# A change to a kernel

A Trainium2 kernel in raw Bass. Each change is traced through the code before it is run; then its result is given, and at the end why.

## The inputs

The reference program's inputs, by name, type and shape:

~~~text
x: float32 [2, 1024, 256]
ctx_1024: float32 [2, 154, 256]
mask_Bx1xSxS2_ik1: int32 [2, 1, 1024, 154]
L0_attn_Wq: float32 [16, 256, 64]
L0_attn_Wk: float32 [16, 256, 64]
L0_attn_Wv: float32 [16, 256, 64]
L0_attn_bq: float32 [16, 64]
L0_attn_bk: float32 [16, 64]
L0_attn_bv: float32 [16, 64]
L0_attn_Wo: float32 [1024, 256]
L0_attn_bo: float32 [256]
L0_xattn_W_out: float32 [256, 256]
L0_xattn_b_out: float32 [256]
L0_ffn_shared_w1: float32 [256, 1024]
L0_ffn_shared_b1: float32 [1024]
L0_ffn_shared_w2: float32 [1024, 256]
L0_ffn_shared_b2: float32 [256]
L0_ffn_router_w: float32 [256, 8]
L0_ffn_router_b: float32 [8]
L0_ffn_exp_w1: float32 [8, 256, 1024]
L0_ffn_exp_b1: float32 [8, 1024]
L0_ffn_exp_w2: float32 [8, 1024, 256]
L0_ffn_exp_b2: float32 [8, 256]
~~~

## The kernel

This version passes the check below. Parts that the changes do not touch are left out, as marked.

~~~python
from contextlib import ExitStack
import numpy as np
import concourse.bass as bass
from concourse import mybir
F32 = mybir.dt.float32
BF16 = mybir.dt.bfloat16
I32 = mybir.dt.int32
U32 = mybir.dt.uint32
ALU = mybir.AluOpType
ACT = mybir.ActivationFunctionType
AX = mybir.AxisListType
ds = bass.ds
P = 128
EPS = 1e-5
MASKED = -1e30
CROSS_MASKED = -1e20
class Chain:
    def __init__(self, eng, sem):
        self.eng, self.sem, self.base, self.k, self.turn, self.per = eng, sem, 0, 0, 0, 0
    def loop(self, turn, per):
        self.base += self.k
        self.turn, self.per, self.k = turn, per, 0
    def end(self, turns):
        assert self.k == self.per, (self.k, self.per)
        self.base += turns * self.per
        self.turn, self.per, self.k = 0, 0, 0
    def __call__(self, ins):
        self.k += 1
        ins.then_inc(self.sem, 1)
        self.eng.wait_ge(self.sem, self.turn * self.per + (self.base + self.k))
def decoder_layer(nc, x, ctx, mask, wq, wk, wv, bq, bk, bv, wo, bo, w_out, b_out,
                  sw1, sb1, sw2, sb2, rw, rb, ew1, eb1, ew2, eb2, out):
    NB, S, D = x.shape
    H, _, DH = wq.shape
    K2 = ctx.shape[1]
    F = sw1.shape[1]
    NE = rw.shape[1]
    T = NB * S
    NT = T // P
    TB = S // P
    C = D // P
    NP = H // 2
    HD = H * DH
    J = HD // P
    FJ = F // P
    CD = D // H
    HC = P // CD
    KR = K2 - P
    RS = 32
    V1 = CD + 1
    BLK = 256
    TT = BLK // P
    NSH = T // BLK
    MAX_BLOCKS = 2 * T // BLK + NE
    assert DH * 2 == P and TB == 8 and C == 2 and 0 < KR <= RS and MAX_BLOCKS % 2 == 0 and HC == 8
    with ExitStack() as stack:
        def sb(name, shape, dt=F32):
            return stack.enter_context(nc.sbuf_tensor(name, shape, dt))
        def sem(name):
            return stack.enter_context(nc.semaphore(name))
        x_sb = sb("x_sb", [P, NT, D])
        xT = sb("xT", [P, C, T])
# ... lines 63 to 90 left out
        def region(*shape, dt=F32):
            words = int(np.prod(shape))
            a = arena[:, place[0]:place[0] + words]
            place[0] += words
            assert place[0] <= arena.shape[1], place[0]
            if dt is not F32:
                a = a.bitcast(dt)
            names = "abcd"[:len(shape)]
            if len(shape) > 1:
                a = a.rearrange(f"p ({' '.join(names)}) -> p {' '.join(names)}",
                                **{n: s for n, s in zip(names, shape)})
            return a
# ... lines 103 to 118 left out
        UH = 4
        NQ = H // UH
# ... lines 121 to 139 left out
        REST = 320
        place[0] = 0
        w1 = [region(C, F) for _ in range(2)]
        w2 = [region(FJ, D) for _ in range(2)]
        hT = region(FJ, BLK)
        xb = [region(TT, D) for _ in range(2)]
        xbT = [region(C, BLK) for _ in range(2)]
        b1 = [region(FJ) for _ in range(2)]
        b2 = [region(D) for _ in range(2)]
        yb = [region(TT, D) for _ in range(2)]
        y_got = [w[0].rearrange("p a b -> p (a b)").rearrange("p (n d) -> p n d", d=D) for w in (w1, w2)]
        route = sb("route", [P, 12, NT, NE])
        hot1, hot2, eq, cand, masked, shifted, expd, both, pos, picked, jm8, pos2 = [
            route[:, i] for i in range(12)]
# ... lines 154 to 166 left out
        xs = nc.dram_tensor("x_sorted", [MAX_BLOCKS * BLK, D], F32, kind="Internal").ap()
        ys = nc.dram_tensor("y_sorted", [MAX_BLOCKS * BLK, D], F32, kind="Internal").ap()
        sc = stack.enter_context(nc.psum_tensor("sc", [P, 4 * 512], F32))
        tp = [stack.enter_context(nc.psum_tensor(f"tp{i}", [P, 512], F32)) for i in range(2)]
        acc = [stack.enter_context(nc.psum_tensor(f"acc{i}", [P, 512], F32)) for i in range(2)]
        def pair(name):
            return [sem(name + "_even"), sem(name + "_odd")]
        pool_step, vector_step = sem("pool_step"), sem("vector_step")
# ... lines 175 to 178 left out
        xn_ready, xn_turned, xT_ready = pair("xn_ready"), pair("xn_turned"), pair("xT_ready")
        w_pair_in, proj_done, q_taken, k_taken, v_taken = [sem(n) for n in (
            "w_pair_in", "proj_done", "q_taken", "k_taken", "v_taken")]
        turned, turned_taken = pair("turned"), pair("turned_taken")
        scores_done, max_done, exp_done, pv_done, o_taken = [sem(n) for n in (
            "scores_done", "max_done", "exp_done", "pv_done", "o_taken")]
        o_staged, mask_staged, mask_ready = pair("o_staged"), pair("mask_staged"), pair("mask_ready")
        o_turned, o_turned_dve, o_turned_act, y_done = [pair(n) for n in (
            "o_turned", "o_turned_dve", "o_turned_act", "y_done")]
        var_done, rstd2_done = pair("var_done"), pair("rstd2_done")
        xn2_ready, xn2_turned, xn2_taken = [pair(n) for n in ("xn2_ready", "xn2_turned", "xn2_taken")]
        energy_done, shifted_done, cexp_done, p_turned, pm_taken, pr_taken, cpv_done = [pair(n) for n in (
            "energy_done", "shifted_done", "cexp_done", "p_turned", "pm_taken", "pr_taken", "cpv_done")]
        o2_ready, o2_turned, o2_taken, y2_done, x3_stored, logits_done, logits_taken = [pair(n) for n in (
            "o2_ready", "o2_turned", "o2_taken", "y2_done", "x3_stored", "logits_done", "logits_taken")]
# ... lines 194 to 196 left out
        h_done, gelu_done, ffn_done, ffn_taken = [sem(n) for n in ("h_done", "gelu_done", "ffn_done", "ffn_taken")]
        yb_taken, y_stored, gathered, final_done, out_stored = (
            pair("yb_taken"), pair("y_stored"), pair("gathered"), sem("final_done"), sem("out_stored"))
        xf = x.rearrange("b (t p) d -> p (b t) d", p=P)
        of = out.rearrange("b (t p) d -> p (b t) d", p=P)
        STEPS = 2 * TB
        TURNS = NB * NP
# ... lines 204 to 206 left out
        FILLS = fills[-1][0]
# ... lines 208 to 210 left out
        def _(sp):
            sp.dma_start(x_sb[:, 0:NT // 2, :], xf[:, 0:NT // 2, :]).then_inc(x_in, 16)
            sp.dma_start(x_sb[:, NT // 2:NT, :], xf[:, NT // 2:NT, :]).then_inc(x_in, 16)
            for b in range(NB):
                sp.dma_start(ctx_in[:, b, 0, :], ctx[b, 0:P, :]).then_inc(small_in, 16)
                sp.dma_start(ctx_in[0:KR, b, 1, :], ctx[b, P:K2, :]).then_inc(small_in, 16)
            for k, w in enumerate((bq, bk, bv)):
                sp.dma_start(bias_in[k * NP:(k + 1) * NP, :], w.rearrange("(p h) d -> p (h d)", h=2)).then_inc(small_in, 16)
            sp.dma_start(b1_in[0:NE * FJ, :], eb1.rearrange("e (j p) -> (e j) p", p=P)).then_inc(small_in, 16)
            sp.dma_start(b1_in[NE * FJ:(NE + 1) * FJ, :], sb1.rearrange("(j p) -> j p", p=P)).then_inc(small_in, 16)
            sp.dma_start(wout_in, w_out.rearrange("(c p) d -> p c d", p=P)).then_inc(small_in, 16)
            with sp.Fori(0, NB) as b:
                with sp.Fori(0, NP) as p:
                    sp.wait_ge(proj_done, (b * NP + p) * 3)
                    for k, w in enumerate((wq, wk, wv)):
                        for c in range(C):
                            sp.dma_start(w_pair[:, k, c, :].rearrange("e (h d) -> e h d", h=2),
                                         w[ds(2 * p, 2), c * P:(c + 1) * P, :].rearrange("h e d -> e h d")
                                         ).then_inc(w_pair_in, 16)
            sp.wait_ge(o_taken, TURNS * STEPS)
            with sp.Fori(0, NB) as b:
                with sp.Fori(0, TB // 2) as j:
                    jj = b * (TB // 2) + j
                    for u in range(2):
                        sp.wait_ge(o_turned[u], jj)
                        sp.dma_start(o_tile[u], o_all[:, ds(jj * 2 + u, 1), :].rearrange("p a n -> p (a n)")
                                     ).then_inc(o_staged[u], 16)
                        sp.wait_ge(mask_ready[u], jj)
                        sp.dma_start(mask_in[u], mask[ds(b, 1), 0, ds((j * 2 + u) * P, P), :]
                                     .rearrange("a p k -> (a p) k")).then_inc(mask_staged[u], 16)
            for u in range(2):
                sp.wait_ge(logits_taken[u], NT // 2)
                sp.wait_ge(x3_stored[u], NT // 2)
            sp.dma_start(w1[1], sw1.rearrange("(c p) f -> p c f", p=P)).then_inc(sw_in, 16)
            sp.dma_start(w2[1], sw2.rearrange("(c p) f -> p c f", p=P)).then_inc(sw_in, 16)
            sp.wait_ge(experts_ready, 1)
            with sp.Fori(0, MAX_BLOCKS // 2) as j:
                for u in range(2):
                    n = j * 2 + u
                    if u == 1:
                        sp.wait_ge(ffn_taken, NSH)
                    sp.wait_ge(yb_taken[u], j)
                    e = sp.value_load(block_expert[0:1, ds(n, 1)], min_val=0, max_val=NE - 1)
                    sp.dma_start(w1[u], ew1[ds(e, 1)].rearrange("a (c p) f -> p (a c) f", p=P)).then_inc(blk_in[u], 16)
                    sp.dma_start(w2[u], ew2[ds(e, 1)].rearrange("a (c p) f -> p (a c) f", p=P)).then_inc(blk_in[u], 16)
                    sp.dma_start(b1[u], b1T[:, ds(e * FJ, FJ)]).then_inc(blk_in[u], 16)
                    sp.dma_start(b2[u], eb2[ds(e, 1), :].rearrange("a d -> (a d)").partition_broadcast(P)
                                 ).then_inc(blk_in[u], 16)
                    sp.wait_ge(scattered, 16 * 2 * NT)
                    sp.dma_start(xb[u], xs[ds(n * BLK, BLK), :].rearrange("(t p) d -> p t d", p=P)
                                 ).then_inc(blk_in[u], 16)
            with sp.Fori(0, NT) as t:
                sp.wait_ge(final_done, t + 1)
                sp.dma_start(of[:, ds(t, 1), :], x_sb[:, ds(t, 1), :]).then_inc(out_stored, 16)
            sp.wait_ge(out_stored, 16 * NT)
        @block.gpsimd
        def _(pool):
            step = Chain(pool, pool_step)
            step(pool.memset(ident[:], 0.0))
            step(pool.affine_select(out=ident[:], in_=ident[:], compare_op=ALU.not_equal, fill=1.0, base=0,
                                    pattern=[[-1, P]], channel_multiplier=1))
            step(pool.tensor_copy(identb[:], ident[:]))
# ... lines 273 to 306 left out
            pool.wait_ge(stats_done, 1)
            step(pool.tensor_scalar(rstd[:], mean_var[:, :, 1], EPS, None, ALU.add))
            pool.tensor_tensor(rstd[:], rstd[:], power[:], ALU.pow).then_inc(rstd_done, 1)
            for n in range(MAX_BLOCKS * TT):
                pool.dma_start(xs[n * P:(n + 1) * P, :], zero_rows[:]).then_inc(xs_zero, 16)
            pool.wait_ge(o_taken, TURNS * STEPS)
            for u in range(2):
                step(pool.memset(pr[u], 0.0))
            pool.sem_inc(zeros_ready, 1)
            with pool.Fori(0, NT // 2) as j:
                for ln in range(2):
                    for u in range(2):
                        pool.wait_ge(var_done[u], j * 2 + ln + 1)
                        pool.tensor_tensor(ln_r[u], ln_var[u], power[:, 0:1], ALU.pow).then_inc(rstd2_done[u], 1)
                for u in range(2):
                    pool.wait_ge(xn2_ready[u], j * 2 + 2)
                    pool.tensor_copy(o_all[:, ds(j * 2 + u, 1), 0:D].rearrange("p a d -> p (a d)"), xn2[u]
                                     ).then_inc(x3_stored[u], 1)
            pool.wait_ge(dest_ready, 2)
            for u in range(2):
                pool.wait_ge(x3_stored[u], NT // 2)
            pool.wait_ge(xs_zero, 16 * MAX_BLOCKS * TT)
            for t in range(NT):
                for k in range(2):
                    pool.indirect_dma_start(xs, bass.IndirectOffsetOnAxis(ap=dest[:, k, t:t + 1], axis=0),
                                            o_all[:, t, 0:D], None).then_inc(scattered, 16)
            with pool.Fori(0, MAX_BLOCKS // 2) as j:
                for u in range(2):
                    n = j * 2 + u
                    pool.wait_ge(yb_taken[u], j + 1)
                    pool.dma_start(ys[ds(n * BLK, BLK), :].rearrange("(t p) d -> p t d", p=P), yb[u]
                                   ).then_inc(y_stored[u], 16)
            for u in range(2):
                pool.wait_ge(y_stored[u], 16 * (MAX_BLOCKS // 2))
            for t in range(NT):
                if t >= 2:
                    pool.wait_ge(final_done, t - 1)
                for k in range(2):
                    pool.indirect_dma_start(y_got[k][:, t % 2, :], None, ys,
                                            bass.IndirectOffsetOnAxis(ap=dest[:, k, t:t + 1], axis=0)
                                            ).then_inc(gathered[t % 2], 16)
        @block.vector
        def _(v):
            step = Chain(v, vector_step)
            v.wait_ge(x_in, 32)
            for t in range(NT):
                st = v.bn_stats(stats[:, t, :], x_sb[:, t, :])
            step(st)
# ... lines 355 to 365 left out
            v.tensor_copy(w_outT[:].rearrange("p c d -> p (c d)"), sc[:, 1024:1536])
            v.tensor_copy(bias_qkv[:].rearrange("p a b -> p (a b)"), sc[:, 1536:1536 + 3 * NP])
            v.tensor_copy(b1T[:], sc[:, 1536 + P:1536 + P + (NE + 1) * FJ]).then_inc(prep_copied, 1)
            v.wait_ge(rstd_done, 1)
            with v.Fori(0, NT // 2) as j:
                for u in range(2):
                    t = j * 2 + u
                    v.wait_ge(xn_turned[u], j)
                    v.tensor_scalar(xn[u], x_sb[:, ds(t, 1), :].rearrange("p a d -> p (a d)"),
                                    mean_var[:, ds(t, 1), 0], rstd[:, ds(t, 1)],
                                    ALU.subtract, ALU.mult).then_inc(xn_ready[u], 1)
            def scaled_q(it):
                v.wait_ge(proj_done, it * 3 + 1)
                for h in range(2):
                    rows = slice(h * DH, (h + 1) * DH)
                    q = v.tensor_scalar(q_pad[h][rows, :], sc[rows, 0:S], bias_qkv[rows, 0, ds(p, 1)],
                                        DH ** -0.5, ALU.add, ALU.mult)
                q.then_inc(q_taken, 1)
            def row_max(it, s):
                n = (s // 2 + 1) * P
                v.wait_ge(scores_done, it * STEPS + s + 1)
                v.tensor_reduce(neg_max[:, s % 2:s % 2 + 1], sc[:, (s % 2) * 1024:(s % 2) * 1024 + n], AX.X, ALU.max,
                                negate=True).then_inc(max_done, 1)
            with v.Fori(0, NB) as b:
                with v.Fori(0, NP) as p:
# ... lines 391 to 397 left out
                    for s in range(STEPS):
# ... lines 399 to 403 left out
                        if s + 2 < STEPS:
                            row_max(it, s + 2)
                        v.wait_ge(exp_done, it * STEPS + s + 1)
                        step(v.reciprocal(row_inv[:, s:s + 1], row_sum[:, s:s + 1]))
                        v.wait_ge(pv_done, it * STEPS + s + 1)
                        v.tensor_scalar(o_all[:, ds(b * TB + s // 2, 1), ds(p * P + (s % 2) * DH, DH)]
                                        .rearrange("p a d -> p (a d)"),
                                        acc[s % 2][:, 0:DH], row_inv[:, s:s + 1], None, ALU.mult).then_inc(o_taken, 1)
            step.end(TURNS)
            def x_tile(t):
                return x_sb[:, ds(t, 1), :].rearrange("p a d -> p (a d)")
            def residual(t, u, add, row):
                step(v.tensor_tensor(x_tile(t), add, x_tile(t), ALU.add))
                step(v.scalar_tensor_tensor(x_tile(t), x_tile(t), 1.0, row, ALU.mult, ALU.add, accum_out=ln_sum[u]))
                step(v.tensor_scalar(ln_sum[u], ln_sum[u], -1.0 / D, None, ALU.mult))
                step(v.tensor_scalar(xn2[u], x_tile(t), ln_sum[u], None, ALU.add))
                step(v.tensor_tensor_reduce(ln_sq[u], xn2[u], xn2[u], 1.0, 0.0, ALU.mult, ALU.add, ln_var[u]))
                v.tensor_scalar(ln_var[u], ln_var[u], 1.0 / D, EPS, ALU.mult, ALU.add).then_inc(var_done[u], 1)
            def normalize(u, ln, jj):
                v.wait_ge(rstd2_done[u], jj * 2 + ln)
                v.tensor_scalar(xn2[u], xn2[u], ln_r[u], None, ALU.mult).then_inc(xn2_ready[u], 1)
            v.wait_ge(rows_in, 64)
            with v.Fori(0, NT // 2) as jj:
                step.loop(jj, 2 * (5 + NQ + 1 + 5))
                for u in range(2):
                    v.wait_ge(mask_staged[u], jj * 16 + 16)
                    v.wait_ge(energy_done[u], jj * NQ)
                    v.tensor_scalar(mask_add[u], mask_in[u], 0.0, CROSS_MASKED, ALU.is_equal, ALU.mult
                                    ).then_inc(mask_ready[u], 1)
                for u in range(2):
                    v.wait_ge(o_turned[u], jj + 1)
                    v.tensor_copy(oT[u][:, 0:4, :].rearrange("p a b -> p (a b)"), sc[:, u * 1024:u * 1024 + 512]
                                  ).then_inc(o_turned_dve[u], 1)
                for u in range(2):
                    v.wait_ge(y_done[u], jj + 1)
                    v.wait_ge(x3_stored[u], jj)
                    residual(jj * 2 + u, u, acc[u][:, 0:D], bo_b[:])
                for u in range(2):
                    normalize(u, 1, jj)
                def shift(k):
                    u, q = k % 2, k // 2
                    v.wait_ge(energy_done[u], jj * NQ + q + 1)
                    e = sc[:, u * 1024:(u + 1) * 1024].rearrange("p (a n) -> p a n", a=2)[:, :, 0:2 * K2] \
                        .rearrange("p a (h k) -> p a h k", h=2)
                    step(v.tensor_reduce(cmax[u].rearrange("p (a h) -> p a h", a=2), e, AX.X, ALU.max))
                    for a in range(2):
                        i = v.tensor_tensor(energy[u][:, 2 * a:2 * a + 2, :], e[:, a],
                                            cmax[u][:, 2 * a:2 * a + 2].unsqueeze(2).to_broadcast([P, 2, K2]),
                                            ALU.subtract)
                    i.then_inc(shifted_done[u], 1)
                shift(0)
                shift(1)
                for k in range(2 * NQ):
                    u, q = k % 2, k // 2
                    v.wait_ge(p_turned[u], jj * NQ + q + 1)
                    v.tensor_copy(prT[u], acc[u][:, REST:REST + P]).then_inc(pr_taken[u], 1)
                    if k + 2 < 2 * NQ:
                        shift(k + 2)
                for u in range(2):
                    v.wait_ge(cpv_done[u], (jj + 1) * NQ)
                    sums = acc[u][:, 0:H * V1].rearrange("p (h d) -> p h d", d=V1)
                    step(v.reciprocal(cinv[u], sums[:, :, CD]))
# ... lines 466 to 472 left out
                for u in range(2):
                    v.wait_ge(logits_done[u], jj + 1)
                    v.tensor_tensor(logits[:, ds(jj * 2 + u, 1), :].rearrange("p a d -> p (a d)"),
                                    acc[u][:, 0:NE], rb_b[:], ALU.add).then_inc(logits_taken[u], 1)
            step.end(NT // 2)
            for u in range(2):
                v.wait_ge(logits_taken[u], NT // 2)
            def over_experts(a):
                return a.unsqueeze(2).to_broadcast([P, NT, NE])
            def top(src, best, at, hot):
                step(v.tensor_reduce(best, src, AX.X, ALU.max))
                step(v.tensor_tensor(eq, src, over_experts(best), ALU.is_equal))
                step(v.tensor_tensor(cand, eq, jm8, ALU.mult))
                step(v.tensor_reduce(at, cand, AX.X, ALU.min))
                step(v.tensor_tensor(hot, jm8, over_experts(at), ALU.is_equal))
# ... lines 488 to 504 left out
            step(v.tensor_reduce(block_f[:], block_ge[:], AX.X, ALU.add))
            v.tensor_scalar(block_expert[:], block_f[:], float(NE - 1), None, ALU.min).then_inc(experts_ready, 1)
            step(v.tensor_tensor(expert_base, blocks_incl, n_blocks, ALU.subtract))
            step(v.tensor_scalar(expert_base, expert_base, float(BLK), None, ALU.mult))
# ... lines 509 to 533 left out
            with v.Fori(0, MAX_BLOCKS // 2) as j:
                for u in range(2):
                    n = j * 2 + u
                    v.wait_ge(xb_turned, n + 1)
                    v.tensor_copy(xbT[u].rearrange("p a b -> p (a b)"), tp[0][:]).then_inc(xb_taken, 1)
                    v.wait_ge(ffn_done, n + NSH + 1)
                    v.wait_ge(y_stored[u], j * 16)
                    for tt in range(TT):
                        y = v.tensor_tensor(yb[u][:, tt, :], acc[tt][:, 0:D], b2[u], ALU.add)
                    y.then_inc(yb_taken[u], 1)
            for t in range(NT):
                v.wait_ge(gathered[t % 2], (t // 2 + 1) * 32)
# ... lines 546 to 548 left out
                                       x_sb[:, t, :], ALU.mult, ALU.add).then_inc(final_done, 1)
        @block.scalar
        def _(act):
            with act.Fori(0, NT // 2) as j:
                for u in range(2):
                    act.wait_ge(xn_turned[u], j + 1)
                    act.activation(xT[:, :, ds((j * 2 + u) * P, P)], tp[u][:, 0:D].rearrange("p (c t) -> p c t", c=C),
                                   ACT.Copy).then_inc(xT_ready[u], 1)
            act.wait_ge(prep_copied, 1)
            def softmax(it, s):
                n = (s // 2 + 1) * P
                act.wait_ge(max_done, it * STEPS + s + 1)
                act.activation(prob[s % 2][:, 0:n], sc[:, (s % 2) * 1024:(s % 2) * 1024 + n], ACT.Exp,
                               bias=neg_max[:, s % 2:s % 2 + 1], accum_out=row_sum[:, s:s + 1]).then_inc(exp_done, 1)
            with act.Fori(0, NB) as b:
                with act.Fori(0, NP) as p:
                    it = b * NP + p
                    act.wait_ge(proj_done, it * 3 + 2)
                    act.activation(kT, sc[:, 1024:2048], ACT.Identity, bias=bias_qkv[:, 1, ds(p, 1)]).then_inc(k_taken, 1)
                    act.wait_ge(proj_done, it * 3 + 3)
                    act.activation(vT, sc[:, 0:1024], ACT.Identity, bias=bias_qkv[:, 2, ds(p, 1)]).then_inc(v_taken, 1)
                    act.wait_ge(turned[1], it * FILLS + 1)
                    act.activation(v_pair[:, 4:8, :].rearrange("p a b -> p (a b)"), tp[1][:], ACT.Copy
# ... lines 572 to 574 left out
                    for s in range(STEPS):
                        for k, t0, m in chunks[s]:
                            if k == 1:
                                act.wait_ge(turned[1], it * FILLS + fills[s][1])
                                act.activation(probT[s % 2][:, t0:t0 + m, :].rearrange("p a b -> p (a b)"),
                                               tp[1][:, 0:m * P], ACT.Copy).then_inc(turned_taken[1], 1)
                        if s + 2 < STEPS:
                            softmax(it, s + 2)
            act.wait_ge(zeros_ready, 1)
            with act.Fori(0, NT // 2) as jj:
                for u in range(2):
                    act.wait_ge(o_turned[u], jj + 1)
                    act.activation(oT[u][:, 4:8, :].rearrange("p a b -> p (a b)"), sc[:, u * 1024 + 512:(u + 1) * 1024],
                                   ACT.Copy).then_inc(o_turned_act[u], 1)
                def take_xn2(ln):
                    for u in range(2):
                        act.wait_ge(xn2_turned[u], jj * 2 + ln)
                        turned_rows = tp[u][:, 0:D].rearrange("p (c t) -> p c t", c=C)
                        i = act.activation(xn2T[u], turned_rows, ACT.Copy)
                        if ln == 2:
                            i = act.activation(xT[:, :, ds((jj * 2 + u) * P, P)], turned_rows, ACT.Copy)
                        i.then_inc(xn2_taken[u], 1)
                take_xn2(1)
                def cross_exp(k):
                    u, q = k % 2, k // 2
                    act.wait_ge(shifted_done[u], jj * NQ + q + 1)
                    act.activation(pm[u], energy[u][:, :, 0:P], ACT.Exp, scale=CD ** -0.5)
                    act.activation(pr[u][:, :, 0:KR], energy[u][:, :, P:K2], ACT.Exp, scale=CD ** -0.5
                                   ).then_inc(cexp_done[u], 1)
                cross_exp(0)
                cross_exp(1)
                for k in range(2 * NQ):
                    u, q = k % 2, k // 2
                    act.wait_ge(p_turned[u], jj * NQ + q + 1)
                    act.activation(pmT[u].rearrange("p a b -> p (a b)"), tp[u][:], ACT.Copy).then_inc(pm_taken[u], 1)
                    if k + 2 < 2 * NQ:
# ... lines 611 to 619 left out
            def gelu(m, bias):
                for k in range(FJ // 2):
                    act.wait_ge(h_done, m * (FJ // 2) + k + 1)
                    for i in range(2):
                        y = act.activation(hT[:, 2 * k + i, :], sc[:, k * 512 + i * BLK:k * 512 + (i + 1) * BLK], ACT.Gelu,
                                           bias=bias[:, 2 * k + i:2 * k + i + 1])
                    y.then_inc(gelu_done, 1)
            with act.Fori(0, NSH) as n:
                gelu(n, b1T[:, NE * FJ:(NE + 1) * FJ])
            with act.Fori(0, MAX_BLOCKS // 2) as j:
                for u in range(2):
                    act.wait_ge(blk_in[u], (j + 1) * 80)
                    gelu(j * 2 + u + NSH, b1[u])
        @block.tensor
        def _(pe):
            pe.wait_ge(consts_ready, 1)
            pe.wait_ge(small_in, 16 * (2 * NB + 6))
            for b in range(NB):
                for c in range(C):
# ... lines 639 to 641 left out
            for ci in range(C):
                for co in range(C):
                    pe.transpose(sc[:, 1024 + ci * D + co * P:1024 + ci * D + (co + 1) * P],
                                 wout_in[:, co, ci * P:(ci + 1) * P], ident[:])
            pe.transpose(sc[:, 1536:1536 + 3 * NP], bias_in[0:3 * NP, :], ident[0:3 * NP, 0:3 * NP])
            nb1 = (NE + 1) * FJ
            pe.transpose(sc[:, 1536 + P:1536 + P + nb1], b1_in[0:nb1, :], ident[0:nb1, 0:nb1]).then_inc(prep_turned, 1)
            with pe.Fori(0, NT // 2) as j:
                for u in range(2):
                    pe.wait_ge(xn_ready[u], j + 1)
                    pe.wait_ge(xT_ready[u], j)
                    for c in range(C):
                        tr = pe.transpose(tp[u][:, c * P:(c + 1) * P], xn[u][:, c * P:(c + 1) * P], ident[:])
                    tr.then_inc(xn_turned[u], 1)
            for u in range(2):
                pe.wait_ge(xT_ready[u], NT // 2)
            pe.wait_ge(prep_copied, 1)
            def project(b, k, at):
                for n in range(S // 512):
                    for c in range(C):
                        mm = pe.matmul(sc[:, at + n * 512:at + (n + 1) * 512], w_pair[:, k, c, :],
                                       xT[:, c, ds(b * S + n * 512, 512)], start=(c == 0), stop=(c == C - 1))
                mm.then_inc(proj_done, 1)
            def scores(s):
                i, h = s // 2, s % 2
                n = (i + 1) * P
                at = h * 1024
                for n0 in range(0, n, 512):
                    w = min(512, n - n0)
                    diag = n0 + w == n
                    mm = pe.matmul(sc[:, at + n0:at + n0 + w], q_pad[h][:, i * P:(i + 1) * P], kT[:, n0:n0 + w],
                                   start=True, stop=not diag)
                pe.matmul(sc[:, at + n - P:at + n], identb[:], causal[:], start=False, stop=True
                          ).then_inc(scores_done, 1)
            with pe.Fori(0, NB) as b:
                with pe.Fori(0, NP) as p:
# ... lines 678 to 692 left out
                    for s in range(STEPS):
                        i, h = s // 2, s % 2
                        pe.wait_ge(exp_done, it * STEPS + s + 1)
                        for k, t0, m in chunks[s]:
                            pe.wait_ge(turned_taken[k], it * FILLS + fills[s][k] - 1)
# ... lines 698 to 700 left out
                            tr.then_inc(turned[k], 1)
                        if s + 2 < STEPS:
                            scores(s + 2)
                        pe.wait_ge(o_taken, it * STEPS + max(s - 1, 0))
                        for k, t0, m in chunks[s]:
                            pe.wait_ge(turned_taken[k], it * FILLS + fills[s][k])
                            if s == 0:
                                pe.wait_ge(turned_taken[1], it * FILLS + 1)
                            for r in range(t0, t0 + m):
                                mm = pe.matmul(acc[h][:, 0:DH], probT[h][:, r, :], v_pair[:, r, h * DH:(h + 1) * DH],
                                               start=(r == 0), stop=(r == i))
                        mm.then_inc(pv_done, 1)
            pe.wait_ge(o_taken, TURNS * STEPS)
            pe.wait_ge(w_in, 32)
            pe.wait_ge(rest_in, 16 * UH * NB)
            with pe.Fori(0, NB) as b:
                with pe.Fori(0, TB // 2) as j:
                    jj = b * (TB // 2) + j
                    for u in range(2):
                        pe.wait_ge(o_staged[u], jj * 16 + 16)
                        for r in range(J):
                            tr = pe.transpose(sc[:, u * 1024 + r * P:u * 1024 + (r + 1) * P],
                                              o_tile[u][:, r * P:(r + 1) * P], ident[:])
                        tr.then_inc(o_turned[u], 1)
                    for u in range(2):
                        pe.wait_ge(o_turned_dve[u], jj + 1)
                        pe.wait_ge(o_turned_act[u], jj + 1)
                        pe.wait_ge(logits_taken[u], jj)
                        for r in range(J):
                            mm = pe.matmul(acc[u][:, 0:D], oT[u][:, r, :], wo_sb[:, r, :], start=(r == 0), stop=(r == J - 1))
                        mm.then_inc(y_done[u], 1)
                    def turn_xn2(ln):
                        for u in range(2):
                            pe.wait_ge(xn2_ready[u], jj * 2 + ln)
                            for c in range(C):
                                tr = pe.transpose(tp[u][:, c * P:(c + 1) * P], xn2[u][:, c * P:(c + 1) * P], ident[:])
                            tr.then_inc(xn2_turned[u], 1)
                    turn_xn2(1)
                    def energies(k):
                        u, q = k % 2, k // 2
                        c, h0 = q * UH // HC, q * UH % HC
                        if q == 0:
                            pe.wait_ge(xn2_taken[u], jj * 2 + 1)
                            pe.wait_ge(mask_ready[u], jj + 1)
                        for a in range(2):
                            bank = sc[:, u * 1024 + a * 512:u * 1024 + a * 512 + 2 * K2]
                            pe.matmul(bank, xn2T[u][:, c, :],
                                      ctx_diag[:, ds(b, 1), c, h0 + 2 * a:h0 + 2 * a + 2, :].rearrange("p a h k -> p (a h k)"),
                                      start=True, stop=False)
                            mm = pe.matmul(bank.rearrange("p (h k) -> p h k", h=2), identb[:],
                                           mask_add[u].unsqueeze(1).to_broadcast([P, 2, K2]), start=False, stop=True)
                        mm.then_inc(energy_done[u], 1)
                    energies(0)
                    energies(1)
                    for k in range(2 * NQ):
                        u, q = k % 2, k // 2
                        pe.wait_ge(cexp_done[u], jj * NQ + q + 1)
                        for r in range(UH):
                            pe.transpose(tp[u][:, r * P:(r + 1) * P], pm[u][:, r, :], ident[:])
                        pe.transpose(acc[u][:, REST:REST + P], pr[u].rearrange("p h k -> p (h k)"), ident[:]
                                     ).then_inc(p_turned[u], 1)
                        if k + 2 < 2 * NQ:
                            energies(k + 2)
                        pe.wait_ge(pr_taken[u], jj * NQ + q + 1)
                        pe.wait_ge(pm_taken[u], jj * NQ + q + 1)
                        at = q * UH * V1
                        pe.matmul(acc[u][:, at:at + UH * V1], prT[u],
# ... lines 768 to 791 left out
            bf = both.rearrange("p t e -> p (t e)")
            pe.matmul(acc[0][:, 0:NT * NE], lower[:], bf, start=True, stop=True)
            pe.matmul(acc[1][:, 0:NT * NE], ones[:], bf, start=True, stop=True).then_inc(counted, 1)
            def ffn(m, w1u, w2u, xT_of):
                for k in range(FJ):
                    for c in range(C):
                        mm = pe.matmul(sc[:, k * BLK:(k + 1) * BLK], w1u[:, c, k * P:(k + 1) * P], xT_of(c),
                                       start=(c == 0), stop=(c == C - 1))
                    if k % 2:
                        mm.then_inc(h_done, 1)
                pe.wait_ge(ffn_taken, m) if m is not None else None
            def ffn_out(m, w2u):
                for k in range(FJ):
                    if k % 2 == 0:
                        pe.wait_ge(gelu_done, m * (FJ // 2) + k // 2 + 1)
                    for tt in range(TT):
                        mm = pe.matmul(acc[tt][:, 0:D], hT[:, k, tt * P:(tt + 1) * P], w2u[:, k, :],
                                       start=(k == 0), stop=(k == FJ - 1))
                mm.then_inc(ffn_done, 1)
            pe.wait_ge(sw_in, 32)
            pe.wait_ge(dest_ready, 2)
            with pe.Fori(0, NSH) as n:
                ffn(n, w1[1], w2[1], lambda c: xT[:, c, ds(n * BLK, BLK)])
                ffn_out(n, w2[1])
            pe.wait_ge(ffn_taken, NSH)
            with pe.Fori(0, MAX_BLOCKS // 2) as j:
                for u in range(2):
                    n = j * 2 + u
                    pe.wait_ge(blk_in[u], (j + 1) * 80)
                    for c in range(C):
                        for tt in range(TT):
                            tr = pe.transpose(tp[0][:, c * BLK + tt * P:c * BLK + (tt + 1) * P],
                                              xb[u][:, tt, c * P:(c + 1) * P], ident[:])
                    tr.then_inc(xb_turned, 1)
                    pe.wait_ge(xb_taken, n + 1)
                    ffn(None, w1[u], w2[u], lambda c: xbT[u][:, c, :])
                    if u == 0:
                        pe.wait_ge(yb_taken[1], j)
                    else:
                        pe.wait_ge(yb_taken[0], j + 1)
                    ffn_out(n + NSH, w2[u])
_INS = ['x', 'ctx_1024', 'mask_Bx1xSxS2_ik1', 'L0_attn_Wq', 'L0_attn_Wk', 'L0_attn_Wv', 'L0_attn_bq', 'L0_attn_bk',
        'L0_attn_bv', 'L0_attn_Wo', 'L0_attn_bo', 'L0_xattn_W_out', 'L0_xattn_b_out', 'L0_ffn_shared_w1',
        'L0_ffn_shared_b1', 'L0_ffn_shared_w2', 'L0_ffn_shared_b2', 'L0_ffn_router_w', 'L0_ffn_router_b',
        'L0_ffn_exp_w1', 'L0_ffn_exp_b1', 'L0_ffn_exp_w2', 'L0_ffn_exp_b2']
def kernel(**inputs):
# ... lines 838 to 843 left out
    for name in _INS:
        a = _np.ascontiguousarray(inputs[name])
        arrays[f"in_{name}_dram"] = a
        args.append(nc.dram_tensor(f"in_{name}_dram", a.shape, _mybir.dt.from_np(a.dtype), kind="ExternalInput").ap())
    shape = inputs['x'].shape
    args.append(nc.dram_tensor("out_dram", shape, _mybir.dt.from_np(_np.dtype('float32')), kind="ExternalOutput").ap())
# ... lines 850 to 853 left out
~~~

## The check

Each version is built for the chip and then run in the instruction-level simulator with its race detector on. The run must end, and the outputs must be finite and agree with the reference within bounds. A version can fail by a data race, a semaphore race, a deadlock, NaN or inf, wrong values, a read of memory that it has not written, or a refusal by the build. The simulator fills memory that was never written with NaN and refuses most reads of bytes that still belong to an earlier tile. The race detector takes semaphore waits and drains, with what follows from them, as order. Queue order serves between TensorE's matmuls and transposes, except in the row-tile case below; on another engine it does not order a compute instruction's write after an earlier compute instruction's read, whatever the distance. It also counts as data races, when nothing orders them, two engines on one PSUM bank and 32-partition quadrant, reads included; two matmuls from different row tiles of one tiling mode into one bank and quadrant; and two Pool instructions in which different Q7 cores both read or both write the same 16 partitions, the cores being counted from each operand's start partition. A wait on an engine's compute instruction covers its earlier compute instructions. Most reads of SBUF or PSUM bytes last written under another tensor's name are refused, padding included.

## Change 1, to the kernel above

~~~diff
--- before.py
+++ after.py
@@ -13,6 +13,7 @@
 P = 128
 EPS = 1e-5
 MASKED = -1e30
+FREE = 1
 CROSS_MASKED = -1e20
 class Chain:
     def __init__(self, eng, sem):
@@ -221,26 +222,26 @@
             sp.dma_start(wout_in, w_out.rearrange("(c p) d -> p c d", p=P)).then_inc(small_in, 16)
             with sp.Fori(0, NB) as b:
                 with sp.Fori(0, NP) as p:
-                    sp.wait_ge(proj_done, (b * NP + p) * 3)
+                    sp.wait_ge(proj_done, (b * NP + p) * 3 + FREE)
                     for k, w in enumerate((wq, wk, wv)):
                         for c in range(C):
                             sp.dma_start(w_pair[:, k, c, :].rearrange("e (h d) -> e h d", h=2),
                                          w[ds(2 * p, 2), c * P:(c + 1) * P, :].rearrange("h e d -> e h d")
                                          ).then_inc(w_pair_in, 16)
-            sp.wait_ge(o_taken, TURNS * STEPS)
+            sp.wait_ge(o_taken, TURNS * STEPS + FREE)
             with sp.Fori(0, NB) as b:
                 with sp.Fori(0, TB // 2) as j:
                     jj = b * (TB // 2) + j
                     for u in range(2):
-                        sp.wait_ge(o_turned[u], jj)
+                        sp.wait_ge(o_turned[u], jj + FREE)
                         sp.dma_start(o_tile[u], o_all[:, ds(jj * 2 + u, 1), :].rearrange("p a n -> p (a n)")
                                      ).then_inc(o_staged[u], 16)
-                        sp.wait_ge(mask_ready[u], jj)
+                        sp.wait_ge(mask_ready[u], jj + FREE)
                         sp.dma_start(mask_in[u], mask[ds(b, 1), 0, ds((j * 2 + u) * P, P), :]
                                      .rearrange("a p k -> (a p) k")).then_inc(mask_staged[u], 16)
             for u in range(2):
-                sp.wait_ge(logits_taken[u], NT // 2)
-                sp.wait_ge(x3_stored[u], NT // 2)
+                sp.wait_ge(logits_taken[u], NT // 2 + FREE)
+                sp.wait_ge(x3_stored[u], NT // 2 + FREE)
             sp.dma_start(w1[1], sw1.rearrange("(c p) f -> p c f", p=P)).then_inc(sw_in, 16)
             sp.dma_start(w2[1], sw2.rearrange("(c p) f -> p c f", p=P)).then_inc(sw_in, 16)
             sp.wait_ge(experts_ready, 1)
@@ -248,8 +249,8 @@
                 for u in range(2):
                     n = j * 2 + u
                     if u == 1:
-                        sp.wait_ge(ffn_taken, NSH)
-                    sp.wait_ge(yb_taken[u], j)
+                        sp.wait_ge(ffn_taken, NSH + FREE)
+                    sp.wait_ge(yb_taken[u], j + FREE)
                     e = sp.value_load(block_expert[0:1, ds(n, 1)], min_val=0, max_val=NE - 1)
                     sp.dma_start(w1[u], ew1[ds(e, 1)].rearrange("a (c p) f -> p (a c) f", p=P)).then_inc(blk_in[u], 16)
                     sp.dma_start(w2[u], ew2[ds(e, 1)].rearrange("a (c p) f -> p (a c) f", p=P)).then_inc(blk_in[u], 16)
@@ -266,6 +267,10 @@
         @block.gpsimd
         def _(pool):
             step = Chain(pool, pool_step)
+            for signal in x3_stored:
+                pool.sem_inc(signal, FREE)
+            for signal in y_stored:
+                pool.sem_inc(signal, 16 * FREE)
             step(pool.memset(ident[:], 0.0))
             step(pool.affine_select(out=ident[:], in_=ident[:], compare_op=ALU.not_equal, fill=1.0, base=0,
                                     pattern=[[-1, P]], channel_multiplier=1))
@@ -309,7 +314,7 @@
             pool.tensor_tensor(rstd[:], rstd[:], power[:], ALU.pow).then_inc(rstd_done, 1)
             for n in range(MAX_BLOCKS * TT):
                 pool.dma_start(xs[n * P:(n + 1) * P, :], zero_rows[:]).then_inc(xs_zero, 16)
-            pool.wait_ge(o_taken, TURNS * STEPS)
+            pool.wait_ge(o_taken, TURNS * STEPS + FREE)
             for u in range(2):
                 step(pool.memset(pr[u], 0.0))
             pool.sem_inc(zeros_ready, 1)
@@ -324,7 +329,7 @@
                                      ).then_inc(x3_stored[u], 1)
             pool.wait_ge(dest_ready, 2)
             for u in range(2):
-                pool.wait_ge(x3_stored[u], NT // 2)
+                pool.wait_ge(x3_stored[u], NT // 2 + FREE)
             pool.wait_ge(xs_zero, 16 * MAX_BLOCKS * TT)
             for t in range(NT):
                 for k in range(2):
@@ -333,11 +338,11 @@
             with pool.Fori(0, MAX_BLOCKS // 2) as j:
                 for u in range(2):
                     n = j * 2 + u
-                    pool.wait_ge(yb_taken[u], j + 1)
+                    pool.wait_ge(yb_taken[u], j + 1 + FREE)
                     pool.dma_start(ys[ds(n * BLK, BLK), :].rearrange("(t p) d -> p t d", p=P), yb[u]
                                    ).then_inc(y_stored[u], 16)
             for u in range(2):
-                pool.wait_ge(y_stored[u], 16 * (MAX_BLOCKS // 2))
+                pool.wait_ge(y_stored[u], 16 * (MAX_BLOCKS // 2) + 16 * FREE)
             for t in range(NT):
                 if t >= 2:
                     pool.wait_ge(final_done, t - 1)
@@ -348,6 +353,8 @@
         @block.vector
         def _(v):
             step = Chain(v, vector_step)
+            for signal in (*mask_ready, *logits_taken, *yb_taken, ffn_taken, o_taken):
+                v.sem_inc(signal, FREE)
             v.wait_ge(x_in, 32)
             for t in range(NT):
                 st = v.bn_stats(stats[:, t, :], x_sb[:, t, :])
@@ -370,12 +377,12 @@
             with v.Fori(0, NT // 2) as j:
                 for u in range(2):
                     t = j * 2 + u
-                    v.wait_ge(xn_turned[u], j)
+                    v.wait_ge(xn_turned[u], j + FREE)
                     v.tensor_scalar(xn[u], x_sb[:, ds(t, 1), :].rearrange("p a d -> p (a d)"),
                                     mean_var[:, ds(t, 1), 0], rstd[:, ds(t, 1)],
                                     ALU.subtract, ALU.mult).then_inc(xn_ready[u], 1)
             def scaled_q(it):
-                v.wait_ge(proj_done, it * 3 + 1)
+                v.wait_ge(proj_done, it * 3 + 1 + FREE)
                 for h in range(2):
                     rows = slice(h * DH, (h + 1) * DH)
                     q = v.tensor_scalar(q_pad[h][rows, :], sc[rows, 0:S], bias_qkv[rows, 0, ds(p, 1)],
@@ -427,22 +434,22 @@
                 step.loop(jj, 2 * (5 + NQ + 1 + 5))
                 for u in range(2):
                     v.wait_ge(mask_staged[u], jj * 16 + 16)
-                    v.wait_ge(energy_done[u], jj * NQ)
+                    v.wait_ge(energy_done[u], jj * NQ + FREE)
                     v.tensor_scalar(mask_add[u], mask_in[u], 0.0, CROSS_MASKED, ALU.is_equal, ALU.mult
                                     ).then_inc(mask_ready[u], 1)
                 for u in range(2):
-                    v.wait_ge(o_turned[u], jj + 1)
+                    v.wait_ge(o_turned[u], jj + 1 + FREE)
                     v.tensor_copy(oT[u][:, 0:4, :].rearrange("p a b -> p (a b)"), sc[:, u * 1024:u * 1024 + 512]
                                   ).then_inc(o_turned_dve[u], 1)
                 for u in range(2):
                     v.wait_ge(y_done[u], jj + 1)
-                    v.wait_ge(x3_stored[u], jj)
+                    v.wait_ge(x3_stored[u], jj + FREE)
                     residual(jj * 2 + u, u, acc[u][:, 0:D], bo_b[:])
                 for u in range(2):
                     normalize(u, 1, jj)
                 def shift(k):
                     u, q = k % 2, k // 2
-                    v.wait_ge(energy_done[u], jj * NQ + q + 1)
+                    v.wait_ge(energy_done[u], jj * NQ + q + 1 + FREE)
                     e = sc[:, u * 1024:(u + 1) * 1024].rearrange("p (a n) -> p a n", a=2)[:, :, 0:2 * K2] \
                         .rearrange("p a (h k) -> p a h k", h=2)
                     step(v.tensor_reduce(cmax[u].rearrange("p (a h) -> p a h", a=2), e, AX.X, ALU.max))
@@ -476,7 +483,7 @@
                                     acc[u][:, 0:NE], rb_b[:], ALU.add).then_inc(logits_taken[u], 1)
             step.end(NT // 2)
             for u in range(2):
-                v.wait_ge(logits_taken[u], NT // 2)
+                v.wait_ge(logits_taken[u], NT // 2 + FREE)
             def over_experts(a):
                 return a.unsqueeze(2).to_broadcast([P, NT, NE])
             def top(src, best, at, hot):
@@ -537,7 +544,7 @@
                     v.wait_ge(xb_turned, n + 1)
                     v.tensor_copy(xbT[u].rearrange("p a b -> p (a b)"), tp[0][:]).then_inc(xb_taken, 1)
                     v.wait_ge(ffn_done, n + NSH + 1)
-                    v.wait_ge(y_stored[u], j * 16)
+                    v.wait_ge(y_stored[u], j * 16 + 16 * FREE)
                     for tt in range(TT):
                         y = v.tensor_tensor(yb[u][:, tt, :], acc[tt][:, 0:D], b2[u], ALU.add)
                     y.then_inc(yb_taken[u], 1)
@@ -549,9 +556,11 @@
                                        x_sb[:, t, :], ALU.mult, ALU.add).then_inc(final_done, 1)
         @block.scalar
         def _(act):
+            for signal in xT_ready:
+                act.sem_inc(signal, FREE)
             with act.Fori(0, NT // 2) as j:
                 for u in range(2):
-                    act.wait_ge(xn_turned[u], j + 1)
+                    act.wait_ge(xn_turned[u], j + 1 + FREE)
                     act.activation(xT[:, :, ds((j * 2 + u) * P, P)], tp[u][:, 0:D].rearrange("p (c t) -> p c t", c=C),
                                    ACT.Copy).then_inc(xT_ready[u], 1)
             act.wait_ge(prep_copied, 1)
@@ -563,9 +572,9 @@
             with act.Fori(0, NB) as b:
                 with act.Fori(0, NP) as p:
                     it = b * NP + p
-                    act.wait_ge(proj_done, it * 3 + 2)
+                    act.wait_ge(proj_done, it * 3 + 2 + FREE)
                     act.activation(kT, sc[:, 1024:2048], ACT.Identity, bias=bias_qkv[:, 1, ds(p, 1)]).then_inc(k_taken, 1)
-                    act.wait_ge(proj_done, it * 3 + 3)
+                    act.wait_ge(proj_done, it * 3 + 3 + FREE)
                     act.activation(vT, sc[:, 0:1024], ACT.Identity, bias=bias_qkv[:, 2, ds(p, 1)]).then_inc(v_taken, 1)
                     act.wait_ge(turned[1], it * FILLS + 1)
                     act.activation(v_pair[:, 4:8, :].rearrange("p a b -> p (a b)"), tp[1][:], ACT.Copy
@@ -583,7 +592,7 @@
             act.wait_ge(zeros_ready, 1)
             with act.Fori(0, NT // 2) as jj:
                 for u in range(2):
-                    act.wait_ge(o_turned[u], jj + 1)
+                    act.wait_ge(o_turned[u], jj + 1 + FREE)
                     act.activation(oT[u][:, 4:8, :].rearrange("p a b -> p (a b)"), sc[:, u * 1024 + 512:(u + 1) * 1024],
                                    ACT.Copy).then_inc(o_turned_act[u], 1)
                 def take_xn2(ln):
@@ -632,6 +641,8 @@
                     gelu(j * 2 + u + NSH, b1[u])
         @block.tensor
         def _(pe):
+            for signal in (proj_done, *xn_turned, *o_turned, *energy_done):
+                pe.sem_inc(signal, FREE)
             pe.wait_ge(consts_ready, 1)
             pe.wait_ge(small_in, 16 * (2 * NB + 6))
             for b in range(NB):
@@ -649,12 +660,12 @@
             with pe.Fori(0, NT // 2) as j:
                 for u in range(2):
                     pe.wait_ge(xn_ready[u], j + 1)
-                    pe.wait_ge(xT_ready[u], j)
+                    pe.wait_ge(xT_ready[u], j + FREE)
                     for c in range(C):
                         tr = pe.transpose(tp[u][:, c * P:(c + 1) * P], xn[u][:, c * P:(c + 1) * P], ident[:])
                     tr.then_inc(xn_turned[u], 1)
             for u in range(2):
-                pe.wait_ge(xT_ready[u], NT // 2)
+                pe.wait_ge(xT_ready[u], NT // 2 + FREE)
             pe.wait_ge(prep_copied, 1)
             def project(b, k, at):
                 for n in range(S // 512):
@@ -701,7 +712,7 @@
                             tr.then_inc(turned[k], 1)
                         if s + 2 < STEPS:
                             scores(s + 2)
-                        pe.wait_ge(o_taken, it * STEPS + max(s - 1, 0))
+                        pe.wait_ge(o_taken, it * STEPS + max(s - 1, 0) + FREE)
                         for k, t0, m in chunks[s]:
                             pe.wait_ge(turned_taken[k], it * FILLS + fills[s][k])
                             if s == 0:
@@ -710,7 +721,7 @@
                                 mm = pe.matmul(acc[h][:, 0:DH], probT[h][:, r, :], v_pair[:, r, h * DH:(h + 1) * DH],
                                                start=(r == 0), stop=(r == i))
                         mm.then_inc(pv_done, 1)
-            pe.wait_ge(o_taken, TURNS * STEPS)
+            pe.wait_ge(o_taken, TURNS * STEPS + FREE)
             pe.wait_ge(w_in, 32)
             pe.wait_ge(rest_in, 16 * UH * NB)
             with pe.Fori(0, NB) as b:
@@ -725,7 +736,7 @@
                     for u in range(2):
                         pe.wait_ge(o_turned_dve[u], jj + 1)
                         pe.wait_ge(o_turned_act[u], jj + 1)
-                        pe.wait_ge(logits_taken[u], jj)
+                        pe.wait_ge(logits_taken[u], jj + FREE)
                         for r in range(J):
                             mm = pe.matmul(acc[u][:, 0:D], oT[u][:, r, :], wo_sb[:, r, :], start=(r == 0), stop=(r == J - 1))
                         mm.then_inc(y_done[u], 1)
@@ -741,7 +752,7 @@
                         c, h0 = q * UH // HC, q * UH % HC
                         if q == 0:
                             pe.wait_ge(xn2_taken[u], jj * 2 + 1)
-                            pe.wait_ge(mask_ready[u], jj + 1)
+                            pe.wait_ge(mask_ready[u], jj + 1 + FREE)
                         for a in range(2):
                             bank = sc[:, u * 1024 + a * 512:u * 1024 + a * 512 + 2 * K2]
                             pe.matmul(bank, xn2T[u][:, c, :],
@@ -813,7 +824,7 @@
             with pe.Fori(0, NSH) as n:
                 ffn(n, w1[1], w2[1], lambda c: xT[:, c, ds(n * BLK, BLK)])
                 ffn_out(n, w2[1])
-            pe.wait_ge(ffn_taken, NSH)
+            pe.wait_ge(ffn_taken, NSH + FREE)
             with pe.Fori(0, MAX_BLOCKS // 2) as j:
                 for u in range(2):
                     n = j * 2 + u
@@ -826,9 +837,9 @@
                     pe.wait_ge(xb_taken, n + 1)
                     ffn(None, w1[u], w2[u], lambda c: xbT[u][:, c, :])
                     if u == 0:
-                        pe.wait_ge(yb_taken[1], j)
+                        pe.wait_ge(yb_taken[1], j + FREE)
                     else:
-                        pe.wait_ge(yb_taken[0], j + 1)
+                        pe.wait_ge(yb_taken[0], j + 1 + FREE)
                     ffn_out(n + NSH, w2[u])
 _INS = ['x', 'ctx_1024', 'mask_Bx1xSxS2_ik1', 'L0_attn_Wq', 'L0_attn_Wk', 'L0_attn_Wv', 'L0_attn_bq', 'L0_attn_bk',
         'L0_attn_bv', 'L0_attn_Wo', 'L0_attn_bo', 'L0_xattn_W_out', 'L0_xattn_b_out', 'L0_ffn_shared_w1',
~~~

### Trace

1. The diff, hunk by hunk.
 - A module constant `FREE = 1` is added.
 - SP: waits on `proj_done`, `o_taken`, `o_turned[u]`, `mask_ready[u]`, `logits_taken[u]` and `x3_stored[u]` rise by 1.
 - SP expert loop: waits on `ffn_taken` and `yb_taken[u]` rise by 1.
 - Pool start: `sem_inc` of `x3_stored` by 1 and of `y_stored` by 16.
 - Pool: waits on `o_taken`, `x3_stored`, `yb_taken` rise by 1, and the one on `y_stored` by 16.
 - Vector start: `sem_inc` by 1 of `mask_ready`, `logits_taken`, `yb_taken`, `ffn_taken`, `o_taken`.
 - Vector: waits on `xn_turned`, `proj_done`, `energy_done` (two), `o_turned`, `x3_stored`, `logits_taken`, `y_stored` rise.
 - Scalar: `sem_inc` of `xT_ready`; waits on `xn_turned` (one), `proj_done` (two), `o_turned` (one) rise.
 - Tensor: `sem_inc` of `proj_done`, `xn_turned`, `o_turned`, `energy_done`; waits on `xT_ready` (two), `o_taken` (two), `logits_taken`, `mask_ready`, `ffn_taken` (one), `yb_taken` (two) rise.
 - No buffer, bank, shape or index changes.

2. Is the shift of `proj_done` consistent? After `pe.sem_inc`, turn 0 leaves 1, then 2, 3, 4 after the three projections. `scaled_q(0)` waits for 2, `act` for 3 and 4, and SP on turn 1 for 3 + 1 = 4. On the last turn, `it = TURNS-1`, the final target is `3*TURNS + 1`, which is exactly the total. Every target still names the same projection, by `mm.then_inc(proj_done, 1)`.

3. `xn_turned[u]` and `xT_ready[u]`. At j=0 vector waits for 1, supplied by `pe.sem_inc`, and writes `xn[u]`. PE waits `xn_ready` 1 and `xT_ready` 1 (from `act.sem_inc`), transposes, and raises `xn_turned` to 2. Scalar waits for 0+1+1 = 2, copies, and raises `xT_ready` to 2. At j=1 PE waits for 2. The last PE wait is `NT // 2 + FREE`, the total. The cycle keeps its old meaning.

4. `o_taken`. Vector raises it to 1 first, and each step s adds 1. PE at s=3 waits `it*STEPS + 2 + 1`: in turn 0 that is 3, which means two real results taken, as before. The SP, Pool and PE waits at the end are `TURNS*STEPS + 1`, the exact total. No printed `o_taken` wait is left at the old value.

5. `o_turned`, `mask_ready`, `energy_done`. For jj=0: SP waits `o_turned` 1 and `mask_ready` 1, both from the initial increments, and stages. Vector waits `energy_done` 1, writes `mask_add`, and `mask_ready` becomes 2. PE `energies` waits `mask_ready` for 0+1+1 = 2. Vector `shift(0)` waits `energy_done` for 0+0+1+1 = 2, which needs one real energy. For jj=1 vector needs `NQ + 1`, so all NQ energies of jj=0. Vector and scalar wait `o_turned` 2 at jj=0, one real transpose group. These agree.

6. `logits_taken` and `x3_stored`. At jj=1 PE waits `logits_taken` 2, one real; vector waits `x3_stored` 2, one real copy by `.then_inc(x3_stored[u], 1)`. The end waits are `NT // 2 + FREE`, the totals. Nothing waits above the total.

7. `yb_taken` and `y_stored`. For block n=0: SP waits `yb_taken[0]` 1; Vector waits `y_stored[0]` 16, from the Pool `sem_inc`, writes `yb[0]`, and `yb_taken[0]` becomes 2. Pool waits 0+1+1 = 2 and stores, so `y_stored[0]` becomes 32. At j=1 vector waits 16+16 = 32, the store of j=0. PE with u=1 at j=0 waits `yb_taken[0]` 2; PE with u=0 at j=1 waits `yb_taken[1]` 2. The last Pool wait is `16*(MAX_BLOCKS//2) + 16`, the total.

8. Is a preset on a semaphore that DMAs increment legal? The Trainium skill's DMA page asks for a dedicated semaphore that is 0 at its first DMA use. `y_stored` holds 16 when its first DMA is issued. The value is a multiple of 16, and the Pool's `sem_inc` comes ahead of all its DMAs on the same queue. The arithmetic holds, but this stays a risk; the printed lines do not show a check for it.

9. Could the presets make a semaphore race? Each preset sits at the head of the queue that makes the real increments: `ffn_taken`, `yb_taken` and the others on vector, `xT_ready` on scalar, the matmul-driven ones on PE. A later increment follows its preset in issue, so a target of k has one set of increments that can meet it. The possibility of a wait met by interchangeable increments closes on that placement. `x3_stored` on Pool is likewise from Pool alone.

10. `ffn_taken`. Vector's preset makes it 1. The waits with the shift are `sp.wait_ge(ffn_taken, NSH + FREE)` and `pe.wait_ge(ffn_taken, NSH + FREE)`. There is a third, inside `ffn`: `pe.wait_ge(ffn_taken, m) if m is not None else None`. It appears in no hunk, so it remains at `m`. Does that weaken anything?

11. The shared loop by hand. n=0: `ffn(0, ...)` fills `sc`, waits for 0, and `ffn_out(0)` writes `acc[0][:, 0:D]` and `acc[1][:, 0:D]`, then raises `ffn_done` to 1. n=1: `ffn(1)` fills `sc`, then waits `ffn_taken >= 1`. The preset alone satisfies it. Before the change the 1 meant that vector had taken result 0. `ffn_out(1)` then writes `acc[0]` with `start=True`. At n=2 the wait for 2 is met after only result 0 has been taken, while result 1 may still be unread. At the last trip n=NSH-1 the target `NSH-1` covers only NSH-2 real takes. Every trip from n=1 is one take short.

12. Does another wait order `ffn_out(1)` behind the read? Its only waits are `gelu_done`; scalar's `gelu` waits only `h_done`, which comes from PE itself. `dest_ready` and `sw_in` are waited before the loop. `acc` has one tensor per `tt`, with no alternate by n. So nothing printed puts the vector read of result n-1 before these matmuls. The reading lines lie in left-out vector lines 509 to 533; the expert loop shows the same accumulators read by `acc[tt][:, 0:D]`, and `ffn_taken` exists as the signal that they have been read.

13. Nature of the failure: PE writing a PSUM bank and quadrant that vector reads, unordered. The detector judges by waits, so a slow gelu does not hide it. The PSUM page warns that such a PE write against a vector read is a collision.

14. Other possibilities: no target exceeds its total, so no hang is shown. Hidden lines might hold further unshifted waits; that cannot be settled here. The one fault found arises in the shared FFN loop on every schedule, ahead of any value comparison. The `y_stored` preset ranks below it as possible only. The forecast is a data race on `acc[0]`/`acc[1]`, between `ffn_out(n)` and vector's read of result n-1.

Verdict before the run: it fails with a data race (chance of passing: 4 in 100).

### Result

The version failed with a data race.

~~~text
PsumBankConflict: PSUM bank conflict (core 0): PE WRITE(acc0) and the earlier DVE READ(acc0) both use PSUM bank 6, partitions 0-31, and nothing orders them: the earlier instruction is DVE instruction #1747 and engine PE is only synchronized with DVE instructions through #1738.
Prior Instruction I-1588 : DVE TensorTensor out=[dt.float32@x_sb_set:R[DVE_tmp_1595][[4096, 128], [1, 256]]] in=[dt.float32@acc0_set:[[512, 128], [1, 256]], dt.float32@x_sb_set:R[DVE_tmp_1595][[4096, 128], [1, 256]]] op=AluOpType.add  update:S[vector_step]++1
Current Instruction I-3002 :  PE Matmult wait:S[gelu_done]>=R[PE_tmp_2999] out=[dt.float32@acc0_set:[[512, 128], [1, 256]]] in=[dt.float32@arena_set+6144:[[14592, 128], [1, 256]], dt.float32@arena_set+8192:[[14592, 128], [1, 128]]] start_tensor_calc=True stop_tensor_calc=False tile_size=(128, 128) tile_position=(0, 0) 
~~~

## Trying a fix

Steps 10 to 12 found this fault: `pe.wait_ge(ffn_taken, m)` inside `ffn` kept its old target while vector's preset raised the count. The message's PE Matmult writing `acc0` after a `gelu_done` wait is `ffn_out`; the DVE TensorTensor reading `acc0` into `x_sb` is the unordered take.

~~~diff
--- before.py
+++ after.py
@@ -811,5 +811,5 @@
                     if k % 2:
                         mm.then_inc(h_done, 1)
-                pe.wait_ge(ffn_taken, m) if m is not None else None
+                pe.wait_ge(ffn_taken, m + FREE) if m is not None else None
             def ffn_out(m, w2u):
                 for k in range(FJ):
~~~

With `m + FREE`, trip n of the shared loop again needs n real takes, so `ffn_out(n)` follows vector's read of result n-1. At n=0 the preset meets the target, and the largest target is NSH, below the total NSH + 1, so no hang arises. The expert loop passes None and is untouched. What remains is an unshifted wait in a left-out line, or trouble from the `y_stored` preset; the printed waits on the other preset semaphores all carry the shift. Chance of passing: 88 in 100.

The patched version stopped with an error in the simulator.

~~~text
RuntimeError: Attempt to update semaphore #204 y_stored_even in software dma but it must start at 0 and instead its value is 16
~~~

### A second try, on top of the first

The first fault is gone from the report and another that it hid now shows, the one step 8 left as a risk. The simulator refuses an update of `y_stored_even` by a software DMA because the semaphore holds 16 and must start at 0. The 16 comes from `pool.sem_inc(signal, 16 * FREE)` over `y_stored`; the DMA is Pool's store of `yb[u]` into `ys`, which carries `.then_inc(y_stored[u], 16)`. `y_stored[1]` has the same preset and would meet the same rule. A multiple of 16 does not help, and neither does queue order. The repair can leave both at 0 and lower the two waits that counted the preset, in vector's expert loop and before Pool's gathers. The other preset semaphores are raised by compute instructions at their printed increments, so their presets can stay.

~~~diff
--- before.py
+++ after.py
@@ -270,6 +270,4 @@
             for signal in x3_stored:
                 pool.sem_inc(signal, FREE)
-            for signal in y_stored:
-                pool.sem_inc(signal, 16 * FREE)
             step(pool.memset(ident[:], 0.0))
             step(pool.affine_select(out=ident[:], in_=ident[:], compare_op=ALU.not_equal, fill=1.0, base=0,
@@ -343,5 +341,5 @@
                                    ).then_inc(y_stored[u], 16)
             for u in range(2):
-                pool.wait_ge(y_stored[u], 16 * (MAX_BLOCKS // 2) + 16 * FREE)
+                pool.wait_ge(y_stored[u], 16 * (MAX_BLOCKS // 2))
             for t in range(NT):
                 if t >= 2:
@@ -545,5 +543,5 @@
                     v.tensor_copy(xbT[u].rearrange("p a b -> p (a b)"), tp[0][:]).then_inc(xb_taken, 1)
                     v.wait_ge(ffn_done, n + NSH + 1)
-                    v.wait_ge(y_stored[u], j * 16 + 16 * FREE)
+                    v.wait_ge(y_stored[u], j * 16)
                     for tt in range(TT):
                         y = v.tensor_tensor(yb[u][:, tt, :], acc[tt][:, 0:D], b2[u], ALU.add)
~~~

Both `y_stored` semaphores start at 0 when Pool issues their first store. Vector waits for 0 at j=0 and for `j * 16` later, which is the store of trip j-1, and Pool's last target, `16 * (MAX_BLOCKS // 2)`, is the total, so neither wait hangs or is met early. The rest of the expert loop keeps its shifted targets, recounted in step 7. The remaining risk is a left-out line that waits on a preset semaphore at its old count. Chance of passing: 93 in 100.

The patched version passed the check.

The pass confirms the two causes together: each shared trip after the first again needs vector's real take, and `y_stored` starts at 0. The patched version was not run on a chip. The patch cures both faults without an added wait. It gives up the preset and shift of `y_stored`; the three hunks for it were tested only together. The `ffn_taken` wait could equally stand just before `ffn_out(n, w2[1])`.

## Why change 1 failed

The rule for the race is the checker's: two engines on one PSUM bank and quadrant must be ordered. Before the change, a count of 1 on `ffn_taken` meant that result 0 had been read. That read and the increment of `ffn_taken` are not printed; both very likely sit in the left-out vector lines. A chip has the same unordered accesses: by the PSUM page an overlap raises `PSUM_COLLISION` and can corrupt the read, and the sum could also be overwritten before it is read.

The second fault falls under the simulator's rule that a semaphore updated by a software DMA starts at 0.

The trace in hindsight. The forecast of a data race was right. Steps 10 and 11 decide it and hold. Step 12 rested in part on left-out vector lines; the message confirms an unordered DVE read of `acc0`, though it does not name the source line. Step 8 quoted the right rule for `y_stored` but left it as a risk, and step 14 ranked it as possible only. It was a second fault, hidden by the race: once the race was mended, the simulator refused the preset outright. The left-out waits of step 14 did not stop the patched version, which still presets every one of these semaphores except `y_stored`.

To carry over. When a semaphore gets a nonzero starting count, list every wait on it, those inside helper functions with a computed target included, and run the second trip by hand. A target left unshifted accepts one real release too few without any hang. Leave a semaphore that a software DMA increments at 0 until its first DMA; the simulator refused a starting count of 16, though it is a multiple of 16.
